# A change to a kernel

A Trainium2 kernel in Tile for eight cores. Each change is traced through the code before it is run; then its result is given, and at the end why.

## The inputs

From the reference program:

~~~python
kernel_name = 'mk_macaron_d1_jaxref_r8_884b83'
~~~

The reference program's inputs, by name, type and shape, before any split over the cores:

~~~text
L0_attn_hidden_states: bfloat16 [8, 512, 128]
L0_attn_Wq: bfloat16 [128, 128]
L0_attn_bq: bfloat16 [128]
L0_attn_Wk: bfloat16 [128, 128]
L0_attn_bk: bfloat16 [128]
L0_attn_Wv: bfloat16 [128, 128]
L0_attn_bv: bfloat16 [128]
L0_attn_Wo: bfloat16 [128, 128]
L0_attn_bo: bfloat16 [128]
L0_attn_memory_keys: bfloat16 [1, 4096, 128]
L0_attn_memory_values: bfloat16 [1, 4096, 128]
L0_attn_memory_age: bfloat16 [1, 4096]
L0_ffn_gate_w: bfloat16 [8, 128]
L0_ffn_expert_bias: bfloat16 [8]
L0_ffn_w_up: bfloat16 [8, 176, 128]
L0_ffn_w_down: bfloat16 [8, 128, 176]
L0_ffn_shared_w_up: bfloat16 [176, 128]
L0_ffn_shared_w_down: bfloat16 [128, 176]
~~~

## The kernel

This version passes the check below.

~~~python
import concourse.tile as tile
from concourse import bass, mybir
from concourse.masks import make_identity
F32 = mybir.dt.float32
BF = mybir.dt.bfloat16
ACTF = mybir.ActivationFunctionType
ALU = mybir.AluOpType
AX = mybir.AxisListType
P = 128
NT = 4
D = 128
NU = 14
MC = 32
SCALE = 128.0 ** -0.5
def input_shard_spec():
    return {"L0_attn_hidden_states": (("core_a", "core_b", "hbm"), None, None)}
def kernel(tc, ins, outs):
    nc = tc.nc
    out = outs[0]
    groups = [(0, 2), (2, 2)]
    x_in = ins["L0_attn_hidden_states"]
    with (
        tc.sbuf_pool(name="const", bufs=1) as cst,
        tc.sbuf_pool(name="work", bufs=2) as wk,
        tc.psum_pool(name="ps", bufs=1) as ps,
    ):
        xt = cst.tile([P, NT, D], BF, name="xt")
        nc.sync.dma_start(out=xt[:], in_=x_in[0].rearrange("(p t) d -> p t d", p=P))
        wuA = cst.tile([P, 8, D], BF, name="wuA")
        nc.scalar.dma_start(out=wuA[:], in_=ins["L0_ffn_w_up"][:, 0:128, :].rearrange("e h d -> h e d"))
        gw = cst.tile([8, D], BF, name="gw")
        nc.sync.dma_start(out=gw[:], in_=ins["L0_ffn_gate_w"][:, :])
        wsu = cst.tile([88, 2, D], BF, name="wsu")
        nc.sync.dma_start(out=wsu[:], in_=ins["L0_ffn_shared_w_up"].rearrange("(p c) d -> p c d", c=2))
        wuB = cst.tile([P, 4, D], BF, name="wuB")
        nc.gpsimd.memset(wuB[:], 0.0)
        wu2 = ins["L0_ffn_w_up"][:, 128:176, :].rearrange("(k a) h d -> a h k d", a=2)
        for a in range(2):
            nc.scalar.dma_start(out=wuB[64 * a:64 * a + 48, :, :], in_=wu2[a])
        wd = cst.tile([P, 8, 176], BF, name="wd")
        nc.sync.dma_start(out=wd[:], in_=ins["L0_ffn_w_down"].rearrange("e d h -> d e h"))
        wsd = cst.tile([P, 176], BF, name="wsd")
        nc.scalar.dma_start(out=wsd[:], in_=ins["L0_ffn_shared_w_down"][:, :])
        eb = cst.tile([P, 8], BF, name="eb")
        nc.scalar.dma_start(out=eb[:], in_=ins["L0_ffn_expert_bias"][:].unsqueeze(0).to_broadcast([P, 8]))
        kk = cst.tile([P, MC, D], BF, name="kk")
        nc.sync.dma_start(out=kk[:], in_=ins["L0_attn_memory_keys"][0].rearrange("(p c) d -> p c d", c=MC))
        wq = cst.tile([P, D], BF, name="wq")
        bq = cst.tile([P, 1], BF, name="bq")
        wo = cst.tile([P, D], BF, name="wo")
        bo = cst.tile([P, D], BF, name="bo")
        vv = cst.tile([P, MC, 130], BF, name="vv")
        nc.sync.dma_start(out=vv[:, :, 0:128], in_=ins["L0_attn_memory_values"][0].rearrange("(p c) d -> p c d", c=MC))
        ident = cst.tile([P, P], BF, name="ident")
        make_identity(nc, ident[:])
        nc.gpsimd.dma_start(out=wq[:], in_=ins["L0_attn_Wq"][:, :])
        nc.gpsimd.dma_start(out=wo[:], in_=ins["L0_attn_Wo"][:, :])
        nc.gpsimd.dma_start(out=bq[:], in_=ins["L0_attn_bq"][:].unsqueeze(1))
        nc.gpsimd.dma_start(out=bo[:], in_=ins["L0_attn_bo"][:].unsqueeze(0).to_broadcast([P, D]))
        junk = cst.tile([P, 512], BF, name="junk")
        mhalf = cst.tile([P, NT], F32, name="mhalf")
        avgm = cst.tile([P, P], BF, name="avgm")
        cen = cst.tile([P, P], BF, name="cen")
        ones = cst.tile([P, P], BF, name="ones")
        selk = cst.tile([64, 9], BF, name="selk")
        sel = cst.tile([64, 9, P], BF, name="sel")
        gT = cst.tile([P, 8], BF, name="gT")
        S8 = cst.tile([P, 8], F32, name="S8")
        wuT = cst.tile([P, NU, P], BF, name="wuT")
        wdT = cst.tile([P, NU, D], BF, name="wdT")
        wdB = cst.tile([P, 4, 2, 64], BF, name="wdB")
        wqT = cst.tile([P, D], BF, name="wqT")
        woT = cst.tile([P, D], BF, name="woT")
        kT = cst.tile([P, MC, P], BF, name="kT")
        shift = cst.tile([P, 1], F32, name="shift")
        RX1 = cst.tile([P, NT, 2, 32], BF, name="RX1")
        RX2 = {}
        for i in range(len(groups)):
            RX2[i] = cst.tile([P, groups[i][1], 2, 32], BF, name=f"RX2_{i}")
        V, A, G = nc.vector, nc.scalar, nc.gpsimd
        def mm(o, l, r, start=True, stop=True):
            nc.tensor.matmul(out=o, lhsT=l, rhs=r, start=start, stop=stop, skip_group_check=True)
        def tpose(o, i, n=P):
            nc.tensor.transpose(o, i, ident[0:n, 0:n])
        def psum(name, shape, dt, tag):
            return ps.tile(shape, dt, name=name, tag=tag, bufs=2 if tag in ("sc", "up") else 1)
        qT = {}
        x1, x1b, x2, o3 = {}, {}, {}, {}
        def ln_stats(src, n, nm):
            st = wk.tile([P, n, 6], F32, name="st" + nm, tag="st")
            mv = wk.tile([P, n, 2], F32, name="mv" + nm, tag="mv")
            rs = wk.tile([P, n, 1], F32, name="rs" + nm, tag="rs")
            for t in range(n):
                V.bn_stats(st[:, t, :], src[:, t, :])
            for t in range(n):
                V.bn_aggr(mv[:, t, :], st[:, t, :])
            V.tensor_scalar(out=rs[:], in0=mv[:, :, 1:2], scalar1=1e-5, scalar2=None, op0=ALU.add)
            G.tensor_tensor(out=rs[:], in0=rs[:], in1=mhalf[:, 0:n].unsqueeze(2), op=ALU.pow)
            return mv, rs
        def ln_T(src, n, nm, tag):
            mv, rs = ln_stats(src, n, nm)
            yield
            xn = wk.tile([P, n, D], BF, name="xn" + nm, tag="xn")
            for t in range(n):
                V.tensor_scalar(out=xn[:, t, :], in0=src[:, t, :], scalar1=mv[:, t, 0:1], scalar2=rs[:, t, :],
                                op0=ALU.subtract, op1=ALU.mult)
            yield
            pt = psum("xp" + nm, [P, n, P], BF, tag)
            for t in range(n):
                tpose(pt[:, t, :], xn[:, t, :])
            xT = wk.tile([P, n * P], BF, name="xT" + nm, tag="xT")
            V.tensor_copy(xT[:].rearrange("p (t k) -> p t k", t=n), pt[:])
            yield xT
        def pre(i):
            n = groups[i][1]
            N = n * P
            nm = f"a{i}"
            xT = None
            for xT in ln_T(x1[i], n, nm, "dn"):
                yield
            qp = psum("qp" + nm, [P, N], F32, "dn")
            mm(qp[:], wqT[:], xT[:])
            qT[i] = wk.tile([P, N], BF, name="qT" + nm, tag="qT")
            V.tensor_scalar(out=qT[i][:], in0=qp[:], scalar1=bq[:, 0:1], scalar2=None, op0=ALU.add)
            yield
        def make_shift(i):
            sp = psum("smp", [P, 512], F32, "sc")
            mm(sp[:], qT[i][:, 0:P], kT[:, 0:4, :].rearrange("p a b -> p (a b)"))
            mx = wk.tile([P, 1], BF, name="mx", tag="mx")
            V.reduce_max(mx[:], sp[:], axis=AX.X)
            mp = psum("mp", [P, 1], F32, "dn")
            mm(mp[:], avgm[:], mx[:])
            V.tensor_copy(shift[:], mp[:])
        def att(i):
            n = groups[i][1]
            N = n * P
            nm = f"a{i}"
            per = 1024 // N
            S = MC // per
            av = None
            prs = {}
            for s in range(S + 2):
                if s < S:
                    sc = psum("sc" + nm, [P, per, N], F32, "sc")
                    for j in range(per):
                        mm(sc[:, j, :], kT[:, s * per + j, :], qT[i][:])
                    prs[s] = wk.tile([P, per, N], BF, name="pr" + nm, tag="pr", bufs=4)
                    A.activation(out=prs[s][:], in_=sc[:], func=ACTF.Exp, bias=shift[:, 0:1], scale=SCALE)
                if s >= 2:
                    if av is None:
                        av = psum("av" + nm, [P, n, 129], F32, "av")
                    for j in range(per):
                        c = (s - 2) * per + j
                        for t in range(n):
                            mm(av[:, t, :], prs[s - 2][:, j, t * P:(t + 1) * P], vv[:, c, 0:129], start=(c == 0 and t == 0), stop=(c == MC - 1))
                yield
            rc = wk.tile([P, n, 1], F32, name="rc" + nm, tag="rc")
            V.reciprocal(rc[:], av[:, :, 128:129])
            mo = wk.tile([P, n, D], BF, name="mo" + nm, tag="mo")
            V.tensor_tensor(out=mo[:], in0=av[:, :, 0:128], in1=rc[:].to_broadcast([P, n, D]), op=ALU.mult)
            yield
            mp2 = psum("mT" + nm, [P, n, P], BF, "av")
            for t in range(n):
                tpose(mp2[:, t, :], mo[:, t, :])
            moT = wk.tile([P, n, P], BF, name="moT" + nm, tag="moT")
            V.tensor_copy(moT[:], mp2[:])
            yield
            op = psum("op" + nm, [P, n, D], F32, "av")
            for t in range(n):
                mm(op[:, t, :], moT[:, t, :], woT[:])
            x2[i] = cst.tile([P, n, D], F32, name=f"x2_{i}")
            V.tensor_tensor(out=x2[i][:], in0=op[:], in1=x1b[i][:], op=ALU.add)
            yield
        def gate2(i, act):
            n = groups[i][1]
            N = n * P
            nm = f"g{i}"
            xT = None
            for xT in ln_T(x2[i], n, nm, "up"):
                yield None
            lg = psum("lg" + nm, [P, n, 8], F32, "up")
            for t in range(n):
                mm(lg[:, t, :], xT[:, t * P:(t + 1) * P], gT[:])
            th = wk.tile([P, n, 8], F32, name="th" + nm, tag="th")
            A.activation(out=th[:], in_=lg[:], func=ACTF.Tanh, scale=0.5)
            yield None
            sg = wk.tile([P, n, 8], F32, name="sg" + nm, tag="sg")
            V.tensor_scalar(out=sg[:], in0=th[:], scalar1=0.5, scalar2=0.5, op0=ALU.mult, op1=ALU.add)
            bi = wk.tile([P, n, 8], F32, name="bi" + nm, tag="bi")
            V.tensor_tensor(out=bi[:], in0=sg[:], in1=eb[:].unsqueeze(1).to_broadcast([P, n, 8]), op=ALU.add)
            m8 = wk.tile([P, n, 8], F32, name="m8" + nm, tag="m8")
            for t in range(n):
                V.max(out=m8[:, t, :], in_=bi[:, t, :])
            for t in range(n):
                V.scalar_tensor_tensor(out=RX2[i][:, t, :, 0:8], in0=bi[:, t, :].unsqueeze(1).to_broadcast([P, 2, 8]),
                                       scalar=m8[:, t, 1:2], in1=sg[:, t, :].unsqueeze(1).to_broadcast([P, 2, 8]),
                                       op0=ALU.is_ge, op1=ALU.mult)
            yield None
            gp = psum("gp" + nm, [64, N], BF, "up")
            for t in range(n):
                tpose(gp[:, t * P:(t + 1) * P], RX2[i][:, t, :, :].rearrange("p a b -> p (a b)"))
            gr = wk.tile([64, N], BF, name="gr" + nm, tag="gr")
            V.tensor_copy(gr[:], gp[:])
            yield (xT[:], xT[:], gr[:])
        def ffn(nm, n, xs, xc, gr, utag, act_relu, pool_sq, fin):
            N = n * P
            U = 512 // N
            xg = wk.tile([P, 8, N], BF, name="xg" + nm, tag="xg")
            h = wk.tile([P, NU, N], BF, name="h" + nm, tag="h")
            dn = None
            todo, sqs = [], []
            cnt = [0]
            nd = [0]
            def bcast(o, e):
                r0 = 32 * (e % 2)
                mm(o, sel[r0:r0 + 32, e, :], gr[r0:r0 + 32, :])
            def evac(u, lo, m, rows):
                r = wk.tile([P, m, N], BF, name="r" + nm, tag="r", bufs=4)
                k = cnt[0]
                cnt[0] += 1
                on_act = k in act_relu
                if on_act:
                    A.activation(out=r[0:rows], in_=u[0:rows], func=ACTF.Relu)
                else:
                    V.tensor_scalar(out=r[0:rows], in0=u[0:rows], scalar1=0.0, scalar2=None, op0=ALU.max)
                def sq():
                    (G if k in pool_sq else V).tensor_tensor(out=h[0:rows, lo:lo + m, :], in0=r[0:rows], in1=r[0:rows], op=ALU.mult)
                if on_act or k in pool_sq:
                    sqs.append(sq)
                else:
                    sq()
                todo.append((lo, m, rows))
            def flush_sq():
                while sqs:
                    sqs.pop(0)()
            def downs(keep):
                nonlocal dn
                while len(todo) > keep:
                    lo, m, rows = todo.pop(0)
                    if dn is None:
                        dn = psum("dn" + nm, [P, n, D], F32, "dn")
                    for c in range(lo, lo + m):
                        for t in range(n):
                            mm(dn[:, t, :], h[0:rows, c, t * P:(t + 1) * P], wdT[0:rows, c, :], start=(nd[0] == 0), stop=(nd[0] == NU * n - 1))
                            nd[0] += 1
            if xs is None:
                xst = wk.tile([P, N], BF, name="xs" + nm, tag="xs")
                b = psum("bs" + nm, [P, N], F32, "up")
                bcast(b[:], 8)
                V.tensor_tensor(out=xst[:], in0=b[:], in1=xc, op=ALU.mult)
                xs = xst[:]
            Q = 8 // (2 * U)
            def scale(q):
                E0 = 2 * U * q
                xq = xg[:, E0:E0 + 2 * U, :].rearrange("p (j i) n -> p i j n", i=2)
                bt = [psum(f"b{k}" + nm, [P, U, N], F32, "up") for k in range(2)]
                for j in range(U):
                    for k in range(2):
                        bcast(bt[k][:, j, :], E0 + 2 * j + k)
                for k in range(2):
                    V.tensor_tensor(out=xq[:, k], in0=bt[k][:], in1=xc.unsqueeze(1).to_broadcast([P, U, N]), op=ALU.mult)
            scale(0)
            us = psum("us" + nm, [P, 2, N], F32, utag)
            for c in range(2):
                mm(us[0:88, c, :], wuT[:, 12 + c, 0:88], xs)
            evac(us, 12, 2, 88)
            yield
            for q in range(Q):
                E0 = 2 * U * q
                for c in range(E0, E0 + 2 * U, U):
                    u = psum("u" + nm, [P, U, N], F32, utag)
                    for k in range(U):
                        mm(u[:, k, :], wuT[:, c + k, :], xg[:, c + k, :])
                    flush_sq()
                    evac(u, c, U, P)
                    downs(2)
                    yield
                if q + 1 < Q:
                    scale(q + 1)
                u = psum("v" + nm, [P, U, N], F32, utag)
                for k in range(U):
                    m = E0 // 2 + k
                    for a in range(2):
                        mm(u[64 * a:64 * a + 64, k, :], wuT[:, 8 + m, 64 * a:64 * a + 64], xg[:, 2 * m + a, :])
                flush_sq()
                evac(u, 8 + E0 // 2, U, P)
                downs(2)
                yield
            flush_sq()
            while todo:
                downs(len(todo) - 1)
                if todo:
                    yield
            fin(dn)
            yield
        def fin1(i):
            t0, n = groups[i]
            def f(dn):
                x1[i] = cst.tile([P, n, D], F32, name=f"x1_{i}")
                V.scalar_tensor_tensor(out=x1[i][:], in0=dn[:], scalar=0.5, in1=xt[:, t0:t0 + n, :], op0=ALU.mult, op1=ALU.add)
                x1b[i] = cst.tile([P, n, D], F32, name=f"x1b_{i}")
                G.tensor_tensor(out=x1b[i][:], in0=x1[i][:], in1=bo[:].unsqueeze(1).to_broadcast([P, n, D]), op=ALU.add)
            return f
        def fin2(i):
            n = groups[i][1]
            def f(dn):
                o3[i] = cst.tile([P, n, D], BF, name=f"o3_{i}")
                V.scalar_tensor_tensor(out=o3[i][:], in0=dn[:], scalar=0.5, in1=x2[i][:], op0=ALU.mult, op1=ALU.add)
            return f
        def run(*gens):
            live = [list(g) if isinstance(g, tuple) else [g, 1] for g in gens]
            while live:
                for g in list(live):
                    for _ in range(g[1]):
                        try:
                            next(g[0])
                        except StopIteration:
                            live.remove(g)
                            break
        def step(g, k=1):
            for _ in range(k):
                try:
                    next(g)
                except StopIteration:
                    return
        ET = mybir.EngineType
        with tc.manual_schedule(engines={ET.PE, ET.Activation, ET.DVE, ET.Pool}):
            V.memset(junk[:], 1.0)
            V.memset(mhalf[:], -0.5)
            V.memset(avgm[:], -SCALE / P)
            V.memset(ones[:], 1.0)
            V.memset(RX1[:], 0.0)
            G.memset(wdB[:], 0.0)
            for i in RX2:
                G.memset(RX2[i][:], 0.0)
            G.memset(vv[:, :, 128:130], 1.0)
            V.tensor_tensor(out=selk[:], in0=ident[0:64, 0:9], in1=ident[0:64, 9:18], op=ALU.add)
            V.tensor_scalar(out=cen[:], in0=ident[:], scalar1=-1.0 / P, scalar2=None, op0=ALU.add)
            V.tensor_tensor(out=selk[:], in0=selk[:], in1=ident[0:64, 32:41], op=ALU.add)
            V.tensor_tensor(out=selk[:], in0=selk[:], in1=ident[0:64, 41:50], op=ALU.add)
            A.copy(sel[:], selk[:].unsqueeze(2).to_broadcast([64, 9, P]))
            wm = psum("wm", [P, 512], F32, "dn")
            for k in range(4):
                mm(wm[:], junk[:, 0:P], junk[:])
            xp = psum("xp", [P, NT, P], BF, "up")
            for t in range(NT):
                tpose(xp[:, t, :], xt[:, t, :])
            mv, rs = None, None
            st = wk.tile([P, NT, 6], F32, name="st1", tag="st1")
            mv = wk.tile([P, NT, 2], F32, name="mv1", tag="mv1")
            rg = wk.tile([P, NT, 9], F32, name="rg1", tag="rg1")
            for t in range(NT):
                V.bn_stats(st[:, t, :], xt[:, t, :])
            for t in range(NT):
                V.bn_aggr(mv[:, t, :], st[:, t, :])
            V.tensor_scalar(out=rg[:, :, 8:9], in0=mv[:, :, 1:2], scalar1=1e-5, scalar2=None, op0=ALU.add)
            G.tensor_tensor(out=rg[:, :, 8:9], in0=rg[:, :, 8:9], in1=mhalf[:].unsqueeze(2), op=ALU.pow)
            xT1 = cst.tile([P, NT * P], BF, name="xT1")
            V.tensor_copy(xT1[:].rearrange("p (t k) -> p t k", t=NT), xp[:])
            t0 = psum("ptg", [P, 512], BF, "up")
            tpose(t0[:, 0:8], gw[:], 8)
            V.tensor_copy(gT[:], t0[:, 0:8])
            xcp = psum("xcp", [P, NT * P], F32, "av")
            mm(xcp[:], cen[:], xT1[:])
            xc1 = cst.tile([P, NT * P], F32, name="xc1")
            A.copy(xc1[:], xcp[:])
            t1 = psum("pts", [P, 8], F32, "up")
            mm(t1[:], ones[:], gT[:])
            V.tensor_copy(S8[:], t1[:])
            lg = psum("lg1", [P, NT, 8], F32, "up")
            for t in range(NT):
                mm(lg[:, t, :], xT1[:, t * P:(t + 1) * P], gT[:])
            nl = wk.tile([P, NT, 8], F32, name="nl1", tag="nl1")
            V.tensor_tensor(out=nl[:], in0=S8[:].unsqueeze(1).to_broadcast([P, NT, 8]), in1=mv[:, :, 0:1].to_broadcast([P, NT, 8]), op=ALU.mult)
            V.tensor_tensor(out=nl[:], in0=lg[:], in1=nl[:], op=ALU.subtract)
            rsb = rg[:, :, 8:9].to_broadcast([P, NT, 8])
            pu = psum("pu", [P, 16, P], BF, "sc")
            for c in range(8):
                tpose(pu[:, c, :], wuA[:, c, :])
            for c in range(2):
                tpose(pu[:, 12 + c, 0:88], wsu[:, c, :], 88)
            for c in range(4):
                tpose(pu[:, 8 + c, :], wuB[:, c, :])
            V.tensor_tensor(out=nl[:], in0=nl[:], in1=rsb, op=ALU.mult)
            th = wk.tile([P, NT, 8], F32, name="th1", tag="th1")
            A.activation(out=th[:], in_=nl[:], func=ACTF.Tanh, scale=0.5)
            A.copy(wuT[:, 0:8, :], pu[:, 0:8, :])
            sg = wk.tile([P, NT, 8], F32, name="sg1", tag="sg1")
            V.tensor_scalar(out=sg[:], in0=th[:], scalar1=0.5, scalar2=0.5, op0=ALU.mult, op1=ALU.add)
            bi = wk.tile([P, NT, 8], F32, name="bi1", tag="bi1")
            V.tensor_tensor(out=bi[:], in0=sg[:], in1=eb[:].unsqueeze(1).to_broadcast([P, NT, 8]), op=ALU.add)
            V.tensor_tensor(out=sg[:], in0=sg[:], in1=rsb, op=ALU.mult)
            m8 = wk.tile([P, NT, 8], F32, name="m81", tag="m81")
            for t in range(NT):
                V.max(out=m8[:, t, :], in_=bi[:, t, :])
            V.tensor_tensor(out=bi[:], in0=bi[:], in1=m8[:, :, 1:2].to_broadcast([P, NT, 8]), op=ALU.is_ge)
            V.tensor_tensor(out=rg[:, :, 0:8], in0=bi[:], in1=sg[:], op=ALU.mult)
            rb = rg[:].unsqueeze(2).to_broadcast([P, NT, 2, 9])
            V.tensor_copy(RX1[:, :, :, 0:9], rb)
            V.tensor_tensor(out=RX1[:, :, :, 9:18], in0=rb, in1=RX1[:, :, :, 0:9], op=ALU.subtract)
            gp = psum("gp1", [64, NT * P], BF, "up")
            for t in range(NT):
                tpose(gp[:, t * P:(t + 1) * P], RX1[:, t, :, :].rearrange("p a b -> p (a b)"))
            gr1 = cst.tile([64, NT * P], BF, name="gr1")
            V.tensor_copy(gr1[:], gp[:])
            V.tensor_copy(wuT[:, 12:14, 0:88], pu[:, 12:14, 0:88])
            V.tensor_copy(wuT[:, 8:12, :], pu[:, 8:12, :])
            G.tensor_copy(wdB[:, :, :, 0:48], wd[:, :, 128:176].rearrange("d (k a) h -> d k a h", a=2))
            def prep_down():
                pd = psum("pd", [P, 16, P], BF, "sc")
                wsdf = wsd[:].rearrange("d (p c) -> d c p", c=2)
                for c in range(8):
                    tpose(pd[:, c, :], wd[:, c, 0:128])
                A.copy(wdT[:, 0:8, :], pd[:, 0:8, :])
                for c in range(2):
                    tpose(pd[0:88, 12 + c, :], wsdf[:, c, :])
                for c in range(4):
                    tpose(pd[:, 8 + c, :], wdB[:, c, :, :].rearrange("d a h -> d (a h)"))
                V.tensor_copy(wdT[0:88, 12:14, :], pd[0:88, 12:14, :])
                V.tensor_copy(wdT[:, 8:12, :], pd[:, 8:12, :])
            def prep_k():
                tq = psum("ptq", [P, 2, P], BF, "av")
                tpose(tq[:, 0, :], wq[:])
                tpose(tq[:, 1, :], wo[:])
                A.copy(wqT[:], tq[:, 0, :])
                A.copy(woT[:], tq[:, 1, :])
                for hh in range(2):
                    pk = psum("pk", [P, 16, P], BF, "sc")
                    for k in range(2):
                        for c in range(8):
                            tpose(pk[:, 8 * k + c, :], kk[:, hh * 16 + 8 * k + c, :])
                        o = kT[:, hh * 16 + 8 * k:hh * 16 + 8 * k + 8, :]
                        if k == 0:
                            V.tensor_copy(o, pk[:, 0:8, :])
                        else:
                            A.copy(o, pk[:, 8:16, :])
                        yield
            def f1(i, utag, act_relu, pool_sq):
                t0, n = groups[i]
                cs = slice(t0 * P, (t0 + n) * P)
                return ffn(f"f{i}", n, None, xc1[:, cs], gr1[:, cs], utag, act_relu, pool_sq, fin1(i))
            ALL = set(range(20))
            g0 = f1(0, "up", ALL, {1, 4})
            step(g0, 1)
            prep_down()
            run(g0, (prep_k(), 1))
            p0 = pre(0)
            f1b = f1(1, "up", {0, 1, 2}, {1, 4})
            run(p0, (f1b, 1)) if False else None
            step(p0, 1)
            step(f1b, 1)
            step(p0, 1)
            step(f1b, 1)
            step(p0, 2)
            make_shift(0)
            step(f1b, 1)
            a0 = att(0)
            step(a0, 1)
            for k in range(5):
                step(a0, 1)
                step(f1b, 2)
            step(f1b, 20)
            p1 = pre(1)
            for k in range(4):
                step(a0, 1)
                step(p1, 1)
            a1 = att(1)
            step(a1, 2)
            step(a0, 20)
            z0 = None
            gg = gate2(0, None)
            for k in range(20):
                try:
                    z0 = next(gg) or z0
                except StopIteration:
                    break
                if k % 2:
                    step(a1, 1)
            f2a = ffn("g0", groups[0][1], z0[0], z0[1], z0[2], "up", {0}, {1, 4}, fin2(0))
            for k in range(4):
                step(a1, 1)
                step(f2a, 2)
            step(a1, 20)
            gg = gate2(1, None)
            z1 = None
            for k in range(20):
                try:
                    z1 = next(gg) or z1
                except StopIteration:
                    break
                step(f2a, 1)
            step(f2a, 30)
            f2b = ffn("g1", groups[1][1], z1[0], z1[1], z1[2], "sc", ALL, {1, 4}, fin2(1))
            step(f2b, 40)
        ev = [cst.tile([P, 8, n, D], BF, name=f"ev{i}") for i, (t0, n) in enumerate(groups)]
        with tc.collective(replica_groups=[list(range(8))], shared_outs=[e[:] for e in ev], sems=len(groups)) as cc:
            for i in range(len(groups)):
                cc.remote_dma_broadcast_einops(ev[i][:].rearrange("p r t d -> p r (t d)"), o3[i][:].rearrange("p t d -> p (t d)"),
                                               remote_sem=cc.sems[i], repeat="R p f -> S p R f")
            for i in range(len(groups)):
                cc.wait_inc(cc.sems[i], 16, acquire=[ev[i][:]])
        of = out.rearrange("r (p t) d -> p r t d", p=P)
        for i, (t0, n) in enumerate(groups):
            nc.sync.dma_start(out=of[:, :, t0:t0 + n, :], in_=ev[i][:])
~~~

## The check

Each version is built for the chip and then run in the instruction-level simulator with its race detector on. The run must end, and the outputs must be finite and agree with the reference within bounds. A version can fail by a data race, a semaphore race, a deadlock, NaN or inf, wrong values, a read of memory that it has not written, or a refusal by the build. The simulator fills memory that was never written with NaN and refuses most reads of bytes that still belong to an earlier tile. Tile gives a tile its slot at its first write; tiles of one tag take their slots in the order in which the code first writes them, while other ready work may be reordered; a deadlock over slots is found when the kernel is built.

## Change 1, to the kernel above

~~~diff
--- before.py
+++ after.py
@@ -17,7 +17,7 @@
 def kernel(tc, ins, outs):
     nc = tc.nc
     out = outs[0]
-    groups = [(0, 2), (2, 2)]
+    groups = [(0, 1), (1, 1), (2, 1), (3, 1)]
     x_in = ins["L0_attn_hidden_states"]
     with (
         tc.sbuf_pool(name="const", bufs=1) as cst,
@@ -30,22 +30,23 @@
         nc.scalar.dma_start(out=wuA[:], in_=ins["L0_ffn_w_up"][:, 0:128, :].rearrange("e h d -> h e d"))
         gw = cst.tile([8, D], BF, name="gw")
         nc.sync.dma_start(out=gw[:], in_=ins["L0_ffn_gate_w"][:, :])
+        eb = cst.tile([P, 8], BF, name="eb")
+        nc.sync.dma_start(out=eb[:], in_=ins["L0_ffn_expert_bias"][:].unsqueeze(0).to_broadcast([P, 8]))
         wsu = cst.tile([88, 2, D], BF, name="wsu")
         nc.sync.dma_start(out=wsu[:], in_=ins["L0_ffn_shared_w_up"].rearrange("(p c) d -> p c d", c=2))
         wuB = cst.tile([P, 4, D], BF, name="wuB")
-        nc.gpsimd.memset(wuB[:], 0.0)
+        nc.vector.memset(wuB[:], 0.0)
         wu2 = ins["L0_ffn_w_up"][:, 128:176, :].rearrange("(k a) h d -> a h k d", a=2)
         for a in range(2):
-            nc.scalar.dma_start(out=wuB[64 * a:64 * a + 48, :, :], in_=wu2[a])
+            nc.sync.dma_start(out=wuB[64 * a:64 * a + 48, :, :], in_=wu2[a])
+        wsd = cst.tile([P, 176], BF, name="wsd")
+        nc.sync.dma_start(out=wsd[:], in_=ins["L0_ffn_shared_w_down"][:, :])
         wd = cst.tile([P, 8, 176], BF, name="wd")
         nc.sync.dma_start(out=wd[:], in_=ins["L0_ffn_w_down"].rearrange("e d h -> d e h"))
-        wsd = cst.tile([P, 176], BF, name="wsd")
-        nc.scalar.dma_start(out=wsd[:], in_=ins["L0_ffn_shared_w_down"][:, :])
-        eb = cst.tile([P, 8], BF, name="eb")
-        nc.scalar.dma_start(out=eb[:], in_=ins["L0_ffn_expert_bias"][:].unsqueeze(0).to_broadcast([P, 8]))
+        wq = cst.tile([P, D], BF, name="wq")
+        nc.sync.dma_start(out=wq[:], in_=ins["L0_attn_Wq"][:, :])
         kk = cst.tile([P, MC, D], BF, name="kk")
         nc.sync.dma_start(out=kk[:], in_=ins["L0_attn_memory_keys"][0].rearrange("(p c) d -> p c d", c=MC))
-        wq = cst.tile([P, D], BF, name="wq")
         bq = cst.tile([P, 1], BF, name="bq")
         wo = cst.tile([P, D], BF, name="wo")
         bo = cst.tile([P, D], BF, name="bo")
@@ -53,7 +54,7 @@
         nc.sync.dma_start(out=vv[:, :, 0:128], in_=ins["L0_attn_memory_values"][0].rearrange("(p c) d -> p c d", c=MC))
         ident = cst.tile([P, P], BF, name="ident")
         make_identity(nc, ident[:])
-        nc.gpsimd.dma_start(out=wq[:], in_=ins["L0_attn_Wq"][:, :])
+        tiny = cst.tile([P, 8], F32, name="tiny")
         nc.gpsimd.dma_start(out=wo[:], in_=ins["L0_attn_Wo"][:, :])
         nc.gpsimd.dma_start(out=bq[:], in_=ins["L0_attn_bq"][:].unsqueeze(1))
         nc.gpsimd.dma_start(out=bo[:], in_=ins["L0_attn_bo"][:].unsqueeze(0).to_broadcast([P, D]))
@@ -116,19 +117,22 @@
             N = n * P
             nm = f"a{i}"
             xT = None
-            for xT in ln_T(x1[i], n, nm, "dn"):
-                yield
-            qp = psum("qp" + nm, [P, N], F32, "dn")
+            for xT in ln_T(x1[i], n, nm, "up"):
+                yield
+            qp = psum("qp" + nm, [P, N], F32, "up")
             mm(qp[:], wqT[:], xT[:])
             qT[i] = wk.tile([P, N], BF, name="qT" + nm, tag="qT")
             V.tensor_scalar(out=qT[i][:], in0=qp[:], scalar1=bq[:, 0:1], scalar2=None, op0=ALU.add)
             yield
+            if i == 0:
+                make_shift(i)
+                yield
         def make_shift(i):
-            sp = psum("smp", [P, 512], F32, "sc")
-            mm(sp[:], qT[i][:, 0:P], kT[:, 0:4, :].rearrange("p a b -> p (a b)"))
+            sp = psum("smp", [P, 256], F32, "up")
+            mm(sp[:], qT[i][:, 0:P], kT[:, 0:2, :].rearrange("p a b -> p (a b)"))
             mx = wk.tile([P, 1], BF, name="mx", tag="mx")
             V.reduce_max(mx[:], sp[:], axis=AX.X)
-            mp = psum("mp", [P, 1], F32, "dn")
+            mp = psum("mp", [P, 1], F32, "up")
             mm(mp[:], avgm[:], mx[:])
             V.tensor_copy(shift[:], mp[:])
         def att(i):
@@ -259,7 +263,9 @@
                         bcast(bt[k][:, j, :], E0 + 2 * j + k)
                 for k in range(2):
                     V.tensor_tensor(out=xq[:, k], in0=bt[k][:], in1=xc.unsqueeze(1).to_broadcast([P, U, N]), op=ALU.mult)
+            yield
             scale(0)
+            yield
             us = psum("us" + nm, [P, 2, N], F32, utag)
             for c in range(2):
                 mm(us[0:88, c, :], wuT[:, 12 + c, 0:88], xs)
@@ -325,66 +331,70 @@
                     return
         ET = mybir.EngineType
         with tc.manual_schedule(engines={ET.PE, ET.Activation, ET.DVE, ET.Pool}):
+            V.memset(tiny[:], 0.0)
+            A.activation(out=tiny[:], in_=tiny[:], func=ACTF.Tanh)
             V.memset(junk[:], 1.0)
             V.memset(mhalf[:], -0.5)
-            V.memset(avgm[:], -SCALE / P)
             V.memset(ones[:], 1.0)
             V.memset(RX1[:], 0.0)
-            G.memset(wdB[:], 0.0)
-            for i in RX2:
-                G.memset(RX2[i][:], 0.0)
-            G.memset(vv[:, :, 128:130], 1.0)
+            V.memset(wdB[:], 0.0)
+            V.memset(avgm[:], -SCALE / P)
             V.tensor_tensor(out=selk[:], in0=ident[0:64, 0:9], in1=ident[0:64, 9:18], op=ALU.add)
             V.tensor_scalar(out=cen[:], in0=ident[:], scalar1=-1.0 / P, scalar2=None, op0=ALU.add)
             V.tensor_tensor(out=selk[:], in0=selk[:], in1=ident[0:64, 32:41], op=ALU.add)
             V.tensor_tensor(out=selk[:], in0=selk[:], in1=ident[0:64, 41:50], op=ALU.add)
-            A.copy(sel[:], selk[:].unsqueeze(2).to_broadcast([64, 9, P]))
             wm = psum("wm", [P, 512], F32, "dn")
-            for k in range(4):
-                mm(wm[:], junk[:, 0:P], junk[:])
+            def warm(k, w=512):
+                for _ in range(k):
+                    mm(wm[:, 0:w], junk[:, 0:P], junk[:, 0:w])
+            warm(4)
             xp = psum("xp", [P, NT, P], BF, "up")
             for t in range(NT):
                 tpose(xp[:, t, :], xt[:, t, :])
-            mv, rs = None, None
             st = wk.tile([P, NT, 6], F32, name="st1", tag="st1")
             mv = wk.tile([P, NT, 2], F32, name="mv1", tag="mv1")
             rg = wk.tile([P, NT, 9], F32, name="rg1", tag="rg1")
+            xT1 = cst.tile([P, NT * P], BF, name="xT1")
+            A.copy(xT1[:].rearrange("p (t k) -> p t k", t=NT), xp[:])
             for t in range(NT):
                 V.bn_stats(st[:, t, :], xt[:, t, :])
             for t in range(NT):
                 V.bn_aggr(mv[:, t, :], st[:, t, :])
             V.tensor_scalar(out=rg[:, :, 8:9], in0=mv[:, :, 1:2], scalar1=1e-5, scalar2=None, op0=ALU.add)
             G.tensor_tensor(out=rg[:, :, 8:9], in0=rg[:, :, 8:9], in1=mhalf[:].unsqueeze(2), op=ALU.pow)
-            xT1 = cst.tile([P, NT * P], BF, name="xT1")
-            V.tensor_copy(xT1[:].rearrange("p (t k) -> p t k", t=NT), xp[:])
+            for i in RX2:
+                G.memset(RX2[i][:], 0.0)
+            G.memset(vv[:, :, 128:130], 1.0)
             t0 = psum("ptg", [P, 512], BF, "up")
             tpose(t0[:, 0:8], gw[:], 8)
             V.tensor_copy(gT[:], t0[:, 0:8])
+            t1 = psum("pts", [P, 8], F32, "up")
+            mm(t1[:], ones[:], gT[:])
+            V.tensor_copy(S8[:], t1[:])
+            nl = wk.tile([P, NT, 8], F32, name="nl1", tag="nl1")
+            V.tensor_tensor(out=nl[:], in0=S8[:].unsqueeze(1).to_broadcast([P, NT, 8]), in1=mv[:, :, 0:1].to_broadcast([P, NT, 8]), op=ALU.mult)
+            lg = psum("lg1", [P, NT, 8], F32, "up")
+            for t in range(NT):
+                mm(lg[:, t, :], xT1[:, t * P:(t + 1) * P], gT[:])
             xcp = psum("xcp", [P, NT * P], F32, "av")
             mm(xcp[:], cen[:], xT1[:])
             xc1 = cst.tile([P, NT * P], F32, name="xc1")
             A.copy(xc1[:], xcp[:])
-            t1 = psum("pts", [P, 8], F32, "up")
-            mm(t1[:], ones[:], gT[:])
-            V.tensor_copy(S8[:], t1[:])
-            lg = psum("lg1", [P, NT, 8], F32, "up")
-            for t in range(NT):
-                mm(lg[:, t, :], xT1[:, t * P:(t + 1) * P], gT[:])
-            nl = wk.tile([P, NT, 8], F32, name="nl1", tag="nl1")
-            V.tensor_tensor(out=nl[:], in0=S8[:].unsqueeze(1).to_broadcast([P, NT, 8]), in1=mv[:, :, 0:1].to_broadcast([P, NT, 8]), op=ALU.mult)
             V.tensor_tensor(out=nl[:], in0=lg[:], in1=nl[:], op=ALU.subtract)
             rsb = rg[:, :, 8:9].to_broadcast([P, NT, 8])
             pu = psum("pu", [P, 16, P], BF, "sc")
             for c in range(8):
                 tpose(pu[:, c, :], wuA[:, c, :])
+            V.tensor_tensor(out=nl[:], in0=nl[:], in1=rsb, op=ALU.mult)
+            th = wk.tile([P, NT, 8], F32, name="th1", tag="th1")
+            A.activation(out=th[:], in_=nl[:], func=ACTF.Tanh, scale=0.5)
+            A.copy(sel[:], selk[:].unsqueeze(2).to_broadcast([64, 9, P]))
+            A.copy(wuT[:, 0:8, :], pu[:, 0:8, :])
             for c in range(2):
                 tpose(pu[:, 12 + c, 0:88], wsu[:, c, :], 88)
             for c in range(4):
                 tpose(pu[:, 8 + c, :], wuB[:, c, :])
-            V.tensor_tensor(out=nl[:], in0=nl[:], in1=rsb, op=ALU.mult)
-            th = wk.tile([P, NT, 8], F32, name="th1", tag="th1")
-            A.activation(out=th[:], in_=nl[:], func=ACTF.Tanh, scale=0.5)
-            A.copy(wuT[:, 0:8, :], pu[:, 0:8, :])
+            warm(3)
             sg = wk.tile([P, NT, 8], F32, name="sg1", tag="sg1")
             V.tensor_scalar(out=sg[:], in0=th[:], scalar1=0.5, scalar2=0.5, op0=ALU.mult, op1=ALU.add)
             bi = wk.tile([P, NT, 8], F32, name="bi1", tag="bi1")
@@ -398,107 +408,106 @@
             rb = rg[:].unsqueeze(2).to_broadcast([P, NT, 2, 9])
             V.tensor_copy(RX1[:, :, :, 0:9], rb)
             V.tensor_tensor(out=RX1[:, :, :, 9:18], in0=rb, in1=RX1[:, :, :, 0:9], op=ALU.subtract)
-            gp = psum("gp1", [64, NT * P], BF, "up")
+            V.tensor_copy(wuT[:, 12:14, 0:88], pu[:, 12:14, 0:88])
+            gp = psum("gp1", [64, NT * P], BF, "dn")
+            gr1 = cst.tile([64, NT * P], BF, name="gr1")
             for t in range(NT):
                 tpose(gp[:, t * P:(t + 1) * P], RX1[:, t, :, :].rearrange("p a b -> p (a b)"))
-            gr1 = cst.tile([64, NT * P], BF, name="gr1")
-            V.tensor_copy(gr1[:], gp[:])
-            V.tensor_copy(wuT[:, 12:14, 0:88], pu[:, 12:14, 0:88])
-            V.tensor_copy(wuT[:, 8:12, :], pu[:, 8:12, :])
-            G.tensor_copy(wdB[:, :, :, 0:48], wd[:, :, 128:176].rearrange("d (k a) h -> d k a h", a=2))
+            V.tensor_copy(gr1[:, 0:P], gp[:, 0:P])
             def prep_down():
-                pd = psum("pd", [P, 16, P], BF, "sc")
-                wsdf = wsd[:].rearrange("d (p c) -> d c p", c=2)
+                V.tensor_copy(wuT[:, 8:12, :], pu[:, 8:12, :])
+                pd = psum("pd", [P, 8, P], BF, "av")
                 for c in range(8):
                     tpose(pd[:, c, :], wd[:, c, 0:128])
-                A.copy(wdT[:, 0:8, :], pd[:, 0:8, :])
+                A.copy(wdT[:, 0:8, :], pd[:])
+                yield
+                V.tensor_copy(gr1[:, P:], gp[:, P:])
+                V.tensor_copy(wdB[:, :, :, 0:48], wd[:, :, 128:176].rearrange("d (k a) h -> d k a h", a=2))
+                wsdf = wsd[:].rearrange("d (p c) -> d c p", c=2)
+                pd = psum("pd", [P, 8, P], BF, "av")
                 for c in range(2):
-                    tpose(pd[0:88, 12 + c, :], wsdf[:, c, :])
+                    tpose(pd[0:88, c, :], wsdf[:, c, :])
                 for c in range(4):
-                    tpose(pd[:, 8 + c, :], wdB[:, c, :, :].rearrange("d a h -> d (a h)"))
-                V.tensor_copy(wdT[0:88, 12:14, :], pd[0:88, 12:14, :])
-                V.tensor_copy(wdT[:, 8:12, :], pd[:, 8:12, :])
+                    tpose(pd[:, 4 + c, :], wdB[:, c, :, :].rearrange("d a h -> d (a h)"))
+                V.tensor_copy(wdT[0:88, 12:14, :], pd[0:88, 0:2, :])
+                V.tensor_copy(wdT[:, 8:12, :], pd[:, 4:8, :])
+                yield
             def prep_k():
                 tq = psum("ptq", [P, 2, P], BF, "av")
                 tpose(tq[:, 0, :], wq[:])
                 tpose(tq[:, 1, :], wo[:])
-                A.copy(wqT[:], tq[:, 0, :])
-                A.copy(woT[:], tq[:, 1, :])
-                for hh in range(2):
-                    pk = psum("pk", [P, 16, P], BF, "sc")
-                    for k in range(2):
-                        for c in range(8):
-                            tpose(pk[:, 8 * k + c, :], kk[:, hh * 16 + 8 * k + c, :])
-                        o = kT[:, hh * 16 + 8 * k:hh * 16 + 8 * k + 8, :]
-                        if k == 0:
-                            V.tensor_copy(o, pk[:, 0:8, :])
-                        else:
-                            A.copy(o, pk[:, 8:16, :])
-                        yield
+                V.tensor_copy(wqT[:], tq[:, 0, :])
+                V.tensor_copy(woT[:], tq[:, 1, :])
+                yield
+                for k in range(4):
+                    pk = psum("pk", [P, 8, P], BF, "av")
+                    for c in range(8):
+                        tpose(pk[:, c, :], kk[:, 8 * k + c, :])
+                    o = kT[:, 8 * k:8 * k + 8, :]
+                    if k % 2 == 0:
+                        V.tensor_copy(o, pk[:])
+                    else:
+                        A.copy(o, pk[:])
+                    yield
             def f1(i, utag, act_relu, pool_sq):
                 t0, n = groups[i]
                 cs = slice(t0 * P, (t0 + n) * P)
-                return ffn(f"f{i}", n, None, xc1[:, cs], gr1[:, cs], utag, act_relu, pool_sq, fin1(i))
+                yield from ffn(f"f{i}", n, None, xc1[:, cs], gr1[:, cs], utag, act_relu, pool_sq, fin1(i))
+            z = {}
+            def gt(i):
+                for r in gate2(i, None):
+                    if r is not None:
+                        z[i] = r
+                    yield
+            def f2(i, utag, act_relu, pool_sq):
+                yield from ffn(f"g{i}", groups[i][1], z[i][0], z[i][1], z[i][2], utag, act_relu, pool_sq, fin2(i))
             ALL = set(range(20))
-            g0 = f1(0, "up", ALL, {1, 4})
-            step(g0, 1)
-            prep_down()
-            run(g0, (prep_k(), 1))
-            p0 = pre(0)
-            f1b = f1(1, "up", {0, 1, 2}, {1, 4})
-            run(p0, (f1b, 1)) if False else None
-            step(p0, 1)
-            step(f1b, 1)
-            step(p0, 1)
-            step(f1b, 1)
-            step(p0, 2)
-            make_shift(0)
-            step(f1b, 1)
-            a0 = att(0)
-            step(a0, 1)
-            for k in range(5):
-                step(a0, 1)
-                step(f1b, 2)
-            step(f1b, 20)
-            p1 = pre(1)
-            for k in range(4):
-                step(a0, 1)
-                step(p1, 1)
-            a1 = att(1)
-            step(a1, 2)
-            step(a0, 20)
-            z0 = None
-            gg = gate2(0, None)
-            for k in range(20):
+            ev = []
+            def plan(gen, start, dt, need=None):
+                ev.append((start, dt, gen, need))
+            PQ = {1}
+            plan(f1(0, "sc", ALL, PQ), 8.0, 0.5)
+            plan(prep_down(), 8.6, 0.9)
+            plan(prep_k(), 10.8, 0.8)
+            plan(pre(0), 12.5, 0.8, (x1, 0))
+            plan(f1(1, "up", ALL, PQ), 12.6, 0.5)
+            plan(att(0), 17.0, 1.2, (qT, 0))
+            plan(pre(1), 17.1, 0.9, (x1, 1))
+            plan(f1(2, "up", ALL, PQ), 17.2, 0.6)
+            plan(att(1), 23.0, 1.2, (qT, 1))
+            plan(pre(2), 22.5, 0.9, (x1, 2))
+            plan(f1(3, "up", ALL, PQ), 22.6, 0.5)
+            plan(gt(0), 26.5, 0.6, (x2, 0))
+            plan(att(2), 29.0, 1.2, (qT, 2))
+            plan(pre(3), 28.5, 0.9, (x1, 3))
+            plan(f2(0, "up", ALL, PQ), 30.1, 0.5, (z, 0))
+            plan(gt(1), 32.5, 0.6, (x2, 1))
+            plan(att(3), 35.0, 1.2, (qT, 3))
+            plan(f2(1, "up", ALL, PQ), 36.0, 0.5, (z, 1))
+            plan(gt(2), 38.5, 0.6, (x2, 2))
+            plan(f2(2, "up", ALL, PQ), 42.3, 0.5, (z, 2))
+            plan(gt(3), 46.0, 0.3, (x2, 3))
+            plan(f2(3, "sc", ALL, PQ), 48.3, 0.5, (z, 3))
+            import heapq
+            hq = [(t0, k, dt, gen, need) for k, (t0, dt, gen, need) in enumerate(ev)]
+            heapq.heapify(hq)
+            while hq:
+                t0, k, dt, gen, need = heapq.heappop(hq)
+                if need is not None and need[1] not in need[0]:
+                    heapq.heappush(hq, (t0 + 0.25, k, dt, gen, need))
+                    continue
                 try:
-                    z0 = next(gg) or z0
+                    next(gen)
                 except StopIteration:
-                    break
-                if k % 2:
-                    step(a1, 1)
-            f2a = ffn("g0", groups[0][1], z0[0], z0[1], z0[2], "up", {0}, {1, 4}, fin2(0))
-            for k in range(4):
-                step(a1, 1)
-                step(f2a, 2)
-            step(a1, 20)
-            gg = gate2(1, None)
-            z1 = None
-            for k in range(20):
-                try:
-                    z1 = next(gg) or z1
-                except StopIteration:
-                    break
-                step(f2a, 1)
-            step(f2a, 30)
-            f2b = ffn("g1", groups[1][1], z1[0], z1[1], z1[2], "sc", ALL, {1, 4}, fin2(1))
-            step(f2b, 40)
-        ev = [cst.tile([P, 8, n, D], BF, name=f"ev{i}") for i, (t0, n) in enumerate(groups)]
-        with tc.collective(replica_groups=[list(range(8))], shared_outs=[e[:] for e in ev], sems=len(groups)) as cc:
+                    continue
+                heapq.heappush(hq, (t0 + dt, k, dt, gen, need))
+        evt = [cst.tile([P, 8, n, D], BF, name=f"ev{i}") for i, (t0, n) in enumerate(groups)]
+        with tc.collective(replica_groups=[list(range(8))], shared_outs=[e[:] for e in evt], sems=len(groups)) as cc:
             for i in range(len(groups)):
-                cc.remote_dma_broadcast_einops(ev[i][:].rearrange("p r t d -> p r (t d)"), o3[i][:].rearrange("p t d -> p (t d)"),
+                cc.remote_dma_broadcast_einops(evt[i][:].rearrange("p r t d -> p r (t d)"), o3[i][:].rearrange("p t d -> p (t d)"),
                                                remote_sem=cc.sems[i], repeat="R p f -> S p R f")
             for i in range(len(groups)):
-                cc.wait_inc(cc.sems[i], 16, acquire=[ev[i][:]])
+                cc.wait_inc(cc.sems[i], 16, acquire=[evt[i][:]])
         of = out.rearrange("r (p t) d -> p r t d", p=P)
         for i, (t0, n) in enumerate(groups):
-            nc.sync.dma_start(out=of[:, :, t0:t0 + n, :], in_=ev[i][:])
+            nc.sync.dma_start(out=of[:, :, t0:t0 + n, :], in_=evt[i][:])
~~~

### Trace

1. The diff, in order.
 - `groups` becomes four groups with n=1, so N=128, U=4, Q=1 and per=8.
 - The loads of eb, wuB, wsd and wq move to the sync queue, and the wuB memset moves to VectorE.
 - `tiny` is new.
 - `pre` moves from tag "dn" to "up" and now calls `make_shift`, which scores 256 keys.
 - `ffn` gains two yields around `scale(0)`.
 - The preamble is reordered: `warm`, `gp1` in "dn", and `gr1` copied in two parts.
 - `prep_down` and `prep_k` become generators on "av".
 - A heap with start times and steps replaces the hand-written interleaving.
 - `ev` is renamed `evt` for the collective.

2. PSUM space. For "sc", `[P, per, N]` F32 is 8*128*4 = 4096 B, two banks, with two slots: 4 banks; `pu` at 16*128*2 = 4096 B fits. For "up", `[P, U, N]` F32 is 2048 B, with two slots: 2 banks. "dn" holds wm at 2048 B: 1 bank. "av" holds xcp and pd `[P, 8, P]` BF at 2048 B: 1 bank. The total is 8 of the 8 banks that the Trainium skill gives (PSUM page).

3. New operands. `V.memset(tiny[:], 0.0)` precedes the Tanh that reads it. `V.memset(wuB[:], 0.0)` fills rows 48-63 and 112-127 before the two DMAs overwrite the others. `eb`, `wsd` and `wq` are each loaded under the same names. GpSimd's compute gets only SBUF operands, RX2, vv and rg among them. All are legal.

4. Does `ffn` cover every chunk with U=4? Chunks c=0 and 4 cover 0..7; `m = E0 // 2 + k` gives 0..3, so xg indices 2m+a cover 0..7; `evac(u, 8 + E0 // 2, U, P)` covers 8..11; `us` covers 12 and 13. That makes 14, and `nd` ends at NU*1-1 = 13. The index suspicion closes.

5. The first trips of the heap. f1(0) runs at 8.0 (xs), 8.5 (scale), 9.0 (us), 9.5 (u, c=0), 10.0 (u, c=4), 10.5 (v), 11.0 (one down) and 11.5 (last down, `fin`, x1[0]). Are its weights ready? `prep_down` at 8.6 writes wuT 8:12 and wdT 0:8, and at about 9.5 wdT 8:14. The first down comes at 10.0, when `todo` reaches 3, and reads wdT 12:14; v at 10.5 reads wuT 8:12. Writers come first in the code, so this closes.

6. Tag "dn". `gp` is read last at 9.5 by `V.tensor_copy(gr1[:, P:], gp[:, P:])`; f1(0) writes its dn first at 10.0. f1(1) starts at 12.6 and writes dn at 14.6, after 11.5, and finishes at 16.1. f1(2) with dt 0.6 holds dn from 19.6 to 21.4, and f1(3) from 24.6 to 26.1. f2(0) follows at about 32. No two overlap in the code.

7. Tag "up" and first use of "sc". Each "up" tile is written and read out within one step of its generator, with at most two live, so the interleaving cannot trap one. `pu` in "sc" is read out at 8.6, and `us` of f1(0) comes at 9.0. This closes.

8. Tag "av", one slot. `xcp` is read by `A.copy(xc1[:], xcp[:])` in the preamble; the `pd` tiles at 8.6 and 9.5 and the `prep_k` tiles at 10.8 to 14.0 each live within one step. kT is complete by 14.0, and the shift made at 15.7 reads its first two chunks. `att` differs: its `av` spans steps.

9. The steps of `att`, with S = 32/8 = 4: index 0..5 is the loop s=0..5, with `av` first written at s=2; index 6 reads it (`rc`, `mo`); index 7 writes and reads `mp2`; index 8 writes `op`, in "av" again, and sets x2. That is nine steps, with "av" in use from index 2 through index 8.

10. The start times. pre(0) begins at 12.5 (x1[0] exists since 11.5); qT[0] appears at index 3, 14.9. So `plan(att(0), 17.0, 1.2, (qT, 0))` is not delayed. pre(1) begins at 17.1 (x1[1] at 16.1) and gives qT[1] at 19.8. So `plan(att(1), 23.0, 1.2, (qT, 1))` is not delayed either.

11. Do att(0) and att(1) cross on "av"? att(0): index 2 at 19.4, index 6 at 24.2, index 7 at 25.4, index 8 at 26.6. att(1): index 2 at 25.4, index 6 at 30.2. Whichever goes first at the near tie at 25.4, the code writes att(1)'s `av` at 25.4, then att(0)'s `op` at 26.6, then att(1)'s matmuls for s=4 and 5 at 27.8 and 29.0, and only at 30.2 the last read of att(1)'s `av`.

12. With one "av" slot, `op` of group 0 needs the release of att(1)'s `av`. That release needs the reads at 30.2, which need PE matmuls that the code places after `op`. Inside `tc.manual_schedule(engines={ET.PE, ...})` PE is named, so its instructions stand in the code's order: `op` waits on matmuls queued behind it. The Trainium skill states that TensorE starts and completes MATMULs in program order (TensorE page), so the queue offers no way round. The old schedule took `step(a1, 2)`, only s=0 and 1, before `step(a0, 20)`; this guard is gone.

13. Does a heap delay rescue it? `need` is tested against qT entries present long before 17.0 and 23.0, so no push by 0.25 occurs. att(1) and att(2) repeat the crossing: 29.0+2.4 = 31.4 against 23.0+9.6 = 32.6. One loophole remains: the builder might move `op`, and what waits for it, behind the later matmuls and the last read of att(1)'s `av`.

14. The remaining places. xT in gate2 has two slots: gt(0), pre(3) and gt(1) write at 27.95, 30.3 and 33.7, and f2(0) last reads its xT by 31.1. `evt` is used consistently, and four semaphores match four groups.

15. Weighing: values, spaces and first writers hold; the single fault is the cycle on the "av" slot, fixed by the written order and found at build time. The forecast is a deadlock over slots, with a small chance that the builder reorders `op` out of the way.

Verdict before the run: it deadlocks (chance of passing: 10 in 100).

### Result

The version deadlocked.

~~~text
concourse.bass_interp.DeadlockException: Deadlock detected!
Tile opa0_803 (needed by I-804, InstMatmult from kernel.py::83) is waiting for a slot of tag 'av' of pool 'ps' (bufs=1); all of that tag's slots are held by ava1_781.
If the tiles on a line above must be live at the same time, raise bufs= for their tag or give some of them another tag.
Core 0, ins I-806, InstTensorTensor from kernel.py::176 deadlocked waiting for instruction I-804, InstMatmult from kernel.py::83 to complete in instruction I-806
Core 0, ins I-808, InstMatmult from kernel.py::83 deadlocked waiting for instruction I-804, InstMatmult from kernel.py::83 to start in instruction I-808
Core 0, ins I-809, InstMatmult from kernel.py::83 deadlocked waiting for instruction I-808, InstMatmult from kernel.py::83 to start in instruction I-809
Core 0, ins I-812, InstMatmult from kernel.py::83 deadlocked waiting for instruction I-811, InstMatmult from kernels/tile_own_1a93a709843
~~~

## Trying a fix

Steps 11 and 12 found this fault. `opa0_803`, needed by I-804 at line 83, is group 0's `op`; `ava1_781` is group 1's `av`. With `bufs=1` and starts 17.0 and 23.0, the tails `mT` and `op` must leave tag "av".

~~~diff
--- before.py
+++ after.py
@@ -164,5 +164,5 @@
             V.tensor_tensor(out=mo[:], in0=av[:, :, 0:128], in1=rc[:].to_broadcast([P, n, D]), op=ALU.mult)
             yield
-            mp2 = psum("mT" + nm, [P, n, P], BF, "av")
+            mp2 = psum("mT" + nm, [P, n, P], BF, "up")
             for t in range(n):
                 tpose(mp2[:, t, :], mo[:, t, :])
@@ -170,5 +170,5 @@
             V.tensor_copy(moT[:], mp2[:])
             yield
-            op = psum("op" + nm, [P, n, D], F32, "av")
+            op = psum("op" + nm, [P, n, D], F32, "up")
             for t in range(n):
                 mm(op[:, t, :], moT[:, t, :], woT[:])
~~~

Only the accumulators then cross on "av": reads at 24.2, 30.2 and 36.2 precede the next first writes at 25.4, 31.4 and 37.4. Both moved tiles are written and read within one step, as is every other "up" tile, and fit its 2048 B slots, so PSUM stays at 8 banks. The "xT", "qT" and "pr" slots also free in written order. A fault that the deadlock hid, in the values or the four-semaphore collective, is the remaining risk. Chance of passing: 85 in 100.

The patched version passed the check.

The pass confirms that the patch cures the fault for the check, though the version was not run on a chip. Every planned start and overlap stays. "must leave tag "av"" is too strong: later starts for `att` could also part the tiles. No run tested the `mp2` line alone. The order 24.2 before 25.4 still hangs on the start times, so "av" needs a recount whenever a start moves.

## Why change 1 failed

A one-slot tag deadlocks when, with PE held to the written order by `tc.manual_schedule`, a second tile's first write stands on PE ahead of matmuls that the holder's last read needs. Here the heap's starts, 6.0 apart, set the tail of `att`, 7.2 to 9.6 after its start, against the next group's first write, which comes 2.4 after its own start and so 8.4 after the first group's. Before the change, `step(a1, 2)` stopped short of that write until `step(a0, 20)` had finished group 0.

On a chip. The build stops while the instructions are being ordered, so no program exists and nothing reaches a chip.

The trace in hindsight. The cause was reached: steps 11 and 12 decide it.

Step 14 is false in one number: "27.95, 30.3 and 33.7". x2[1] appears at 32.6, after gt(1)'s start of 32.5, so one push of 0.25 moves that start to 32.75 and its xT to 33.95. The closing holds, since f2(0) last reads its xT at 31.1. Step 4's 13 is the value of `nd` at the last matmul; the counter itself ends at 14, which leaves that closing as it was. Step 1 is false in saying that `prep_k` becomes a generator: it already yielded before the change, and its `tq` was already in "av". Only `prep_down` becomes one, and nothing later rests on the difference.

Two doubts are settled by the message. The near tie at 25.4 went to `mT`, because `op` is the tile that waits; had group 1's `av` come first, `mT` of group 0 would have waited in its place. Step 13's loophole, a builder moving `op` behind the later matmuls, was a guess about the builder; the written order stood. The patched version passed with both tail tiles in "up", which agrees with the nine-step count of step 9 and with step 7's account of "up".

To carry over. When hand-placed generators are re-interleaved, list for each tag the step that first writes and the step that last reads each tile. Check that no further tile of that tag is first written while all its slots are held and every release still depends on later work of the same in-order engine.
